# Scale operand of the masked score reduction in the Vector engine's part of the layer 0 attention

A Trainium2 kernel in raw Bass, reviewed for correctness before it was run.

## The reference

~~~python
import numpy as np
import jax
import jax.numpy as jnp
def _softmax(x, axis=-1):
    return jax.nn.softmax(x, axis=axis)
def _gelu(x):
    return jax.nn.gelu(x, approximate=True)
def _silu(x):
    return jax.nn.silu(x)
def _sigmoid(x):
    return jax.nn.sigmoid(x)
def _layernorm(x, axis=-1, eps=1e-05):
    m = jnp.mean(x, axis=axis, keepdims=True)
    v = jnp.var(x, axis=axis, keepdims=True)
    return (x - m) / jnp.sqrt(v + eps)
def _scatter_add(tgt, idx, src, axis=0):
    return tgt.at[idx].add(src)
def _segment_sum(src, seg, n):
    return jax.ops.segment_sum(src, seg, n)
kernel_name = 'mk_adaln_ffn_d2_seqx_r4_59dd1c'
def setup_inputs(seed: int=0):
    np.random.seed(seed)
    _w = jnp.asarray
    def _rec_inputs():
        import jax
        import jax.numpy as jnp
        _rk = jax.random.key(seed)
        x = -0.003407 + 1.001 * jax.random.normal(jax.random.fold_in(_rk, 1), (8, 256, 512), jnp.float32)
        _lenS = 256 - jax.random.randint(jax.random.fold_in(_rk, 7), (8,), 0, max(1, 256 // 4) + 1, jnp.int32)
        _lenS2 = 256 - jax.random.randint(jax.random.fold_in(_rk, 8), (8,), 0, max(1, 256 // 4) + 1, jnp.int32)
        itok_Bx257_0_4111 = jax.random.randint(jax.random.fold_in(_rk, 11), (8, 257), 0, 1028, jnp.int32)
        itok_B_37_3939 = jax.random.randint(jax.random.fold_in(_rk, 12), (8,), 37, 985, jnp.int32)
        itok_B_0_6 = jax.random.randint(jax.random.fold_in(_rk, 13), (8,), 0, 7, jnp.int32)
        return (x, itok_Bx257_0_4111, itok_B_37_3939, itok_B_0_6)
    x, itok_Bx257_0_4111, itok_B_37_3939, itok_B_0_6 = _rec_inputs()
    def _L0_cond_setup():
        import jax, jax.numpy as jnp
        import numpy as np
        H, G, HD = (8, 4, 64)
        GSZ = H // G
        BLOCK = 16
        WINDOW = 256
        SCALE = 256.0 ** (-0.5)
        EPS = 1e-06
        THETA = 10000.0
        B, T, D = (16, 4, 512)
        NBLK = 257
        def _rms(x, scale):
            var = jnp.mean(x * x, axis=-1, keepdims=True)
            return x * jax.lax.rsqrt(var + EPS) * (1.0 + scale)
        def _rope(x, pos):
            half = HD // 2
            inv = 1.0 / THETA ** (jnp.arange(half, dtype=jnp.float32) / half)
            ang = pos[:, :, None].astype(jnp.float32) * inv
            cos = jnp.cos(ang)[:, None, :, :]
            sin = jnp.sin(ang)[:, None, :, :]
            x1, x2 = (x[..., :half], x[..., half:])
            return jnp.concatenate([x1 * cos - x2 * sin, x2 * cos + x1 * sin], axis=-1)
        key = jax.random.key(seed)
        ks = jax.random.split(key, 10)
        inv_d = 1.0 / np.sqrt(D)
        return {'x': jax.random.normal(ks[0], (B, T, D), jnp.float32), 'Wq': jax.random.normal(ks[1], (H * HD, D), jnp.float32) * inv_d, 'Wk': jax.random.normal(ks[2], (G * HD, D), jnp.float32) * inv_d, 'Wv': jax.random.normal(ks[3], (G * HD, D), jnp.float32) * inv_d, 'Wo': jax.random.normal(ks[4], (D, H * HD), jnp.float32) * inv_d, 'q_norm_scale': jax.random.normal(ks[5], (HD,), jnp.float32) * 0.02, 'k_norm_scale': jax.random.normal(ks[6], (HD,), jnp.float32) * 0.02, 'k_blocks': jax.random.normal(ks[7], (B * NBLK, G, BLOCK, HD), jnp.float32), 'v_blocks': jax.random.normal(ks[8], (B * NBLK, G, BLOCK, HD), jnp.float32), 'block_tables': jnp.arange(B * NBLK, dtype=jnp.int32).reshape(B, NBLK), 'kv_lens': jax.random.randint(ks[9], (B,), 0, 1024, dtype=jnp.int32)}
    _L0_cond_all = _L0_cond_setup()
    _L0_cond_in = {k: v for k, v in _L0_cond_all.items() if k in ('Wq', 'Wk', 'Wv', 'Wo', 'q_norm_scale', 'k_norm_scale', 'k_blocks', 'v_blocks')}
    del _L0_cond_all
    def _L0_ffn_setup():
        import jax, jax.numpy as jnp
        import numpy as np
        TOP_K = 2
        key = jax.random.key(seed)
        ks = jax.random.split(key, 7)
        B, S, H = (2, 512, 512)
        E, A, NS = (8, 64, 4096)
        x = jax.random.normal(ks[0], (B, S, H), jnp.float32)
        gate_w = jax.random.normal(ks[1], (E, H), jnp.float32) * 0.01
        W = jax.random.normal(ks[2], (H, H), jnp.float32) * 0.02
        atoms = jax.random.normal(ks[3], (A, NS), jnp.float32) * 0.02
        expert_atom_weights = jax.random.normal(ks[4], (E, A), jnp.float32) * 0.1
        importance = jax.random.normal(ks[5], (E, NS), jnp.float32) * 0.1
        mask_idx = jax.random.randint(ks[6], (NS,), 0, H * H, jnp.int32)
        return dict(x=x, gate_w=gate_w, W=W, atoms=atoms, expert_atom_weights=expert_atom_weights, importance=importance, mask_idx=mask_idx)
    _L0_ffn_all = _L0_ffn_setup()
    _L0_ffn_in = {k: v for k, v in _L0_ffn_all.items() if k in ('gate_w', 'W', 'atoms', 'expert_atom_weights', 'importance', 'mask_idx')}
    del _L0_ffn_all
    def _L1_cond_setup():
        import jax, jax.numpy as jnp
        import numpy as np
        B, T, D_IN, D_OUT = (16, 512, 512, 512)
        N_ADAPTERS, RANK = (8, 16)
        key = jax.random.key(seed)
        k_x, k_w, k_a, k_b, k_s, k_idx = jax.random.split(key, 6)
        x = jax.random.normal(k_x, (B, T, D_IN), dtype=jnp.float32)
        W = jax.random.normal(k_w, (D_OUT, D_IN), dtype=jnp.float32) * (1.0 / np.sqrt(D_IN))
        A = jax.random.normal(k_a, (N_ADAPTERS, RANK, D_IN), dtype=jnp.float32) * 0.02
        Bm = jax.random.normal(k_b, (N_ADAPTERS, D_OUT, RANK), dtype=jnp.float32) * 0.02
        scalings = jnp.ones((N_ADAPTERS,), dtype=jnp.float32)
        adapter_idx = jax.random.randint(k_idx, (B,), 0, N_ADAPTERS, dtype=jnp.int32)
        return {'x': x, 'W': W, 'A': A, 'Bm': Bm, 'scalings': scalings, 'adapter_idx': adapter_idx}
    _L1_cond_all = _L1_cond_setup()
    _L1_cond_in = {k: v for k, v in _L1_cond_all.items() if k in ('W', 'A', 'Bm', 'scalings')}
    del _L1_cond_all
    def _L1_ffn_setup():
        import jax, jax.numpy as jnp
        import numpy as np
        NUM_EXPERTS = 8
        HIDDEN = 512
        INTER = 512
        TOP_K = 2
        key = jax.random.key(seed)
        ks = jax.random.split(key, 7)
        hidden_states = jax.random.normal(ks[0], (4, 512, HIDDEN), dtype=jnp.float32)
        gate_w = jax.random.normal(ks[1], (HIDDEN, NUM_EXPERTS), dtype=jnp.float32) * 0.02
        fc1_w = jax.random.normal(ks[2], (NUM_EXPERTS, HIDDEN, INTER), dtype=jnp.float32) * 0.02
        fc1_b = jnp.zeros((NUM_EXPERTS, INTER), dtype=jnp.float32)
        fc2_w = jax.random.normal(ks[3], (NUM_EXPERTS, INTER, HIDDEN), dtype=jnp.float32) * 0.02
        fc2_b = jnp.zeros((NUM_EXPERTS, HIDDEN), dtype=jnp.float32)
        alpha = jax.random.normal(ks[4], (NUM_EXPERTS,), dtype=jnp.float32)
        return {'hidden_states': hidden_states, 'gate_w': gate_w, 'fc1_w': fc1_w, 'fc1_b': fc1_b, 'fc2_w': fc2_w, 'fc2_b': fc2_b, 'alpha': alpha}
    _L1_ffn_all = _L1_ffn_setup()
    _L1_ffn_in = {k: v for k, v in _L1_ffn_all.items() if k in ('gate_w', 'fc1_w', 'fc1_b', 'fc2_w', 'fc2_b', 'alpha')}
    del _L1_ffn_all
    return {'x': x, 'itok_Bx257_0_4111': itok_Bx257_0_4111, 'itok_B_37_3939': itok_B_37_3939, 'itok_B_0_6': itok_B_0_6, 'L0_cond_Wq': _L0_cond_in['Wq'], 'L0_cond_Wk': _L0_cond_in['Wk'], 'L0_cond_Wv': _L0_cond_in['Wv'], 'L0_cond_Wo': _L0_cond_in['Wo'], 'L0_cond_q_norm_scale': _L0_cond_in['q_norm_scale'], 'L0_cond_k_norm_scale': _L0_cond_in['k_norm_scale'], 'L0_cond_k_blocks': _L0_cond_in['k_blocks'], 'L0_cond_v_blocks': _L0_cond_in['v_blocks'], 'L0_ffn_gate_w': _L0_ffn_in['gate_w'], 'L0_ffn_W': _L0_ffn_in['W'], 'L0_ffn_atoms': _L0_ffn_in['atoms'], 'L0_ffn_expert_atom_weights': _L0_ffn_in['expert_atom_weights'], 'L0_ffn_importance': _L0_ffn_in['importance'], 'L0_ffn_mask_idx': _L0_ffn_in['mask_idx'], 'L1_cond_W': _L1_cond_in['W'], 'L1_cond_A': _L1_cond_in['A'], 'L1_cond_Bm': _L1_cond_in['Bm'], 'L1_cond_scalings': _L1_cond_in['scalings'], 'L1_ffn_gate_w': _L1_ffn_in['gate_w'], 'L1_ffn_fc1_w': _L1_ffn_in['fc1_w'], 'L1_ffn_fc1_b': _L1_ffn_in['fc1_b'], 'L1_ffn_fc2_w': _L1_ffn_in['fc2_w'], 'L1_ffn_fc2_b': _L1_ffn_in['fc2_b'], 'L1_ffn_alpha': _L1_ffn_in['alpha']}
def reference(x, itok_Bx257_0_4111, itok_B_37_3939, itok_B_0_6, L0_cond_Wq, L0_cond_Wk, L0_cond_Wv, L0_cond_Wo, L0_cond_q_norm_scale, L0_cond_k_norm_scale, L0_cond_k_blocks, L0_cond_v_blocks, L0_ffn_gate_w, L0_ffn_W, L0_ffn_atoms, L0_ffn_expert_atom_weights, L0_ffn_importance, L0_ffn_mask_idx, L1_cond_W, L1_cond_A, L1_cond_Bm, L1_cond_scalings, L1_ffn_gate_w, L1_ffn_fc1_w, L1_ffn_fc1_b, L1_ffn_fc2_w, L1_ffn_fc2_b, L1_ffn_alpha):
    import jax
    import jax.numpy as jnp
    def _L0_cond_ref(x, Wq, Wk, Wv, Wo, q_norm_scale, k_norm_scale, k_blocks, v_blocks, block_tables, kv_lens):
        import jax, jax.numpy as jnp
        import numpy as np
        H, G, HD = (8, 4, 64)
        GSZ = H // G
        BLOCK = 16
        WINDOW = 256
        SCALE = 256.0 ** (-0.5)
        EPS = 1e-06
        THETA = 10000.0
        B, T, D = (16, 4, 512)
        NBLK = 257
        def _rms(x, scale):
            var = jnp.mean(x * x, axis=-1, keepdims=True)
            return x * jax.lax.rsqrt(var + EPS) * (1.0 + scale)
        def _rope(x, pos):
            half = HD // 2
            inv = 1.0 / THETA ** (jnp.arange(half, dtype=jnp.float32) / half)
            ang = pos[:, :, None].astype(jnp.float32) * inv
            cos = jnp.cos(ang)[:, None, :, :]
            sin = jnp.sin(ang)[:, None, :, :]
            x1, x2 = (x[..., :half], x[..., half:])
            return jnp.concatenate([x1 * cos - x2 * sin, x2 * cos + x1 * sin], axis=-1)
        Bx, Tx, _ = x.shape
        q = jnp.einsum('btd,od->bto', x, Wq).reshape(Bx, Tx, H, HD).transpose(0, 2, 1, 3)
        k = jnp.einsum('btd,od->bto', x, Wk).reshape(Bx, Tx, G, HD).transpose(0, 2, 1, 3)
        v = jnp.einsum('btd,od->bto', x, Wv).reshape(Bx, Tx, G, HD).transpose(0, 2, 1, 3)
        q = _rms(q, q_norm_scale)
        k = _rms(k, k_norm_scale)
        pos = kv_lens[:, None] + jnp.arange(Tx, dtype=jnp.int32)
        q = _rope(q, pos)
        k = _rope(k, pos)
        slot = pos // BLOCK
        off = pos % BLOCK
        blk = jnp.take_along_axis(block_tables, slot, axis=1)
        k_blocks = k_blocks.at[blk, :, off, :].set(k.transpose(0, 2, 1, 3))
        v_blocks = v_blocks.at[blk, :, off, :].set(v.transpose(0, 2, 1, 3))
        k_all = k_blocks[block_tables].transpose(0, 2, 1, 3, 4).reshape(Bx, G, -1, HD)
        v_all = v_blocks[block_tables].transpose(0, 2, 1, 3, 4).reshape(Bx, G, -1, HD)
        S = k_all.shape[2]
        qg = q.reshape(Bx, G, GSZ, Tx, HD)
        scores = jnp.einsum('bghtd,bgsd->bghts', qg, k_all) * SCALE
        kpos = jnp.arange(S, dtype=jnp.int32)
        allowed = (kpos[None, None, :] <= pos[:, :, None]) & (kpos[None, None, :] > pos[:, :, None] - WINDOW)
        scores = jnp.where(allowed[:, None, None, :, :], scores, -jnp.inf)
        p = jax.nn.softmax(scores, axis=-1)
        o = jnp.einsum('bghts,bgsd->bghtd', p, v_all).reshape(Bx, H, Tx, HD)
        o = o.transpose(0, 2, 1, 3).reshape(Bx, Tx, H * HD)
        return jnp.einsum('bto,do->btd', o, Wo)
    def _L0_ffn_ref(x, gate_w, W, atoms, expert_atom_weights, importance, mask_idx):
        import jax, jax.numpy as jnp
        import numpy as np
        TOP_K = 2
        B, S, H = x.shape
        xt = x.reshape(-1, H)
        logits = jnp.clip(xt @ gate_w.T, -50.0, 50.0)
        top_w, top_idx = jax.lax.top_k(logits, TOP_K)
        rw = jax.nn.softmax(top_w, axis=-1)
        deltas = jax.nn.softmax(expert_atom_weights, axis=-1) @ atoms
        weighted = deltas * jax.nn.sigmoid(importance)
        rows = mask_idx // H
        cols = mask_idx % H
        vals = jnp.einsum('tk,tks->ts', rw, weighted[top_idx])
        xg = xt[:, cols]
        contrib = jax.ops.segment_sum((xg * vals).T, rows, num_segments=H)
        out = xt @ W.T + contrib.T
        return out.reshape(B, S, H)
    def _L1_cond_ref(x, W, A, Bm, scalings, adapter_idx):
        import jax, jax.numpy as jnp
        import numpy as np
        B, T, D_IN, D_OUT = (16, 512, 512, 512)
        N_ADAPTERS, RANK = (8, 16)
        H = jnp.einsum('btd,od->bto', x, W)
        A_b = A[adapter_idx]
        B_b = Bm[adapter_idx]
        s_b = scalings[adapter_idx]
        xa = jnp.einsum('btd,brd->btr', x, A_b)
        delta = jnp.einsum('btr,bor->bto', xa, B_b)
        delta = jax.lax.stop_gradient(delta * s_b[:, None, None])
        return H + delta
    def _L1_ffn_ref(hidden_states, gate_w, fc1_w, fc1_b, fc2_w, fc2_b, alpha):
        import jax, jax.numpy as jnp
        import numpy as np
        NUM_EXPERTS = 8
        HIDDEN = 512
        INTER = 512
        TOP_K = 2
        B, S, H = hidden_states.shape
        x = hidden_states.reshape(-1, H)
        probs = jax.nn.softmax(x @ gate_w, axis=-1)
        gate_score, gate_idx = jax.lax.top_k(probs, TOP_K)
        gate_score = gate_score / jnp.sum(gate_score, axis=-1, keepdims=True)
        onehot = jax.nn.one_hot(gate_idx, NUM_EXPERTS, dtype=x.dtype)
        combine = jnp.einsum('tk,tke->te', gate_score, onehot) * alpha[None, :]
        h = jnp.einsum('th,ehi->eti', x, fc1_w) + fc1_b[:, None, :]
        h = jax.nn.gelu(h, approximate=False)
        y = jnp.einsum('eti,eih->eth', h, fc2_w) + fc2_b[:, None, :]
        out = jnp.einsum('eth,te->th', y, combine)
        return out.reshape(B, S, H)
    x = x + _L0_ffn_ref(_L0_cond_ref(x, L0_cond_Wq, L0_cond_Wk, L0_cond_Wv, L0_cond_Wo, L0_cond_q_norm_scale, L0_cond_k_norm_scale, L0_cond_k_blocks, L0_cond_v_blocks, itok_Bx257_0_4111, itok_B_37_3939), L0_ffn_gate_w, L0_ffn_W, L0_ffn_atoms, L0_ffn_expert_atom_weights, L0_ffn_importance, L0_ffn_mask_idx)
    x = x + _L1_ffn_ref(_L1_cond_ref(x, L1_cond_W, L1_cond_A, L1_cond_Bm, L1_cond_scalings, itok_B_0_6), L1_ffn_gate_w, L1_ffn_fc1_w, L1_ffn_fc1_b, L1_ffn_fc2_w, L1_ffn_fc2_b, L1_ffn_alpha)
    return x
_drawn_inputs = setup_inputs
def setup_inputs(seed=0):
    import zlib
    import numpy as np
    out = dict(_drawn_inputs(seed))
    spreads = {'L1_cond_scalings': (1.0, 0.6), 'L1_ffn_fc1_b': (0.0, 0.408), 'L1_ffn_fc2_b': (0.0, 0.1)}
    factors = {'L0_cond_Wq': 3.057,
     'L0_cond_Wk': 19.862,
     'L0_cond_q_norm_scale': 8.0,
     'L0_cond_k_norm_scale': 64.0,
     'L0_cond_k_blocks': 4.105,
     'L0_ffn_gate_w': 37.903,
     'L0_ffn_atoms': 25.087,
     'L0_ffn_expert_atom_weights': 37.31,
     'L0_ffn_importance': 56.304,
     'L1_cond_A': 3.047,
     'L1_cond_Bm': 3.445,
     'L0_cond_Wv': 3.22}
    for name, (base, spread) in spreads.items():
        noise = np.random.default_rng([zlib.crc32(name.encode()), seed]).standard_normal(out[name].shape)
        drawn = base * np.exp(spread * noise) if base else spread * noise
        out[name] = jnp.asarray(drawn.astype(out[name].dtype))
    for name, factor in factors.items():
        out[name] = (out[name] * factor).astype(out[name].dtype)
    return out
~~~

## The kernel before

This version passed the check below.

Parts that the change does not touch are left out, as marked.

~~~python
import numpy as np
import concourse.bass as bass
from concourse import mybir
from contextlib import ExitStack
F32 = mybir.dt.float32
BF16 = mybir.dt.bfloat16
I32 = mybir.dt.int32
ALU = mybir.AluOpType
ACT = mybir.ActivationFunctionType
AX = mybir.AxisListType.X
P = 128
NB, T, D = 8, 256, 512
N = NB * T
NT = N // P
KC = D // P
NH, NG, HD = 8, 4, 64
BLK, NBLK = 16, 257
NPHYS = 16 * NBLK
SEQ = BLK * NBLK
WIN = 256
NJ = 2 * WIN
NC = NJ // P
KW = WIN + P
SB = NJ // BLK + 1
SW = T // BLK + 1
SCALE = 256.0 ** -0.5
RMS_EPS = 1e-6
THETA = 10000.0
NE = 8
NS = 4096
ST = NS // P
NTILE = (2 * N + NE * (P - 1)) // P
PAIRS = (NTILE + 1) // 2
BOTH, LAST = (0, 1), tuple(range(NTILE - 2 * (PAIRS - 1)))
REGION = N + P
ROWS = NE * REGION + NE * P
CELLS = D * D
MW = 3
DX = D + 4
DG = D + NE
RANK = 16
BIG = 1e30
NQK = NH + NG
QK = NQK * HD
HEADS = (0, 2, 1, 3, 4, 6, 5, 7)
# ... lines 46 to 55 left out
def program(nc, d):
    ctx = ExitStack()
    with ctx:
        def sb(name, shape, dt=F32):
            return ctx.enter_context(nc.sbuf_tensor(name, shape, dt))
        def sem(name):
            return ctx.enter_context(nc.semaphore(name))
# ... lines 63 to 102 left out
        q_t = [words(R2, 3072 + 1024 * s, [4, T]) for s in range(2)]
        msk_s = [words(R2, 12800 + KW * s, [KW]) for s in range(4)]
        prob = [words(R2, 5888 + KW * s, [KW]) for s in range(4)]
        prob_t = [words(R2, base, [4, NJ // P - 1, P]) for base in (7424, 14336)]
        mask = words(R2, 8960, [2, KW])
        beyond = words(R2, 9728, [NJ])
        o_t = [words(R2, base, [KC, P]) for base in (10240, 15872)]
# ... lines 110 to 138 left out
        b1_rows = sb("b1_rows", [NE * KC, P])[:]
        band = sb("band", [P, KW], BF16)
        jrow = sb("jrow", [P, NJ], BF16)
        gate0 = sb("gate0", [P, KC, NE])
# ... lines 143 to 186 left out
        sums = sb("sums", [P, 16])
        rsum = sb("rsum", [P, NH])
        junk = sb("junk", [P, 16])
        junk_a = sb("junk_a", [P, 4])
# ... lines 191 to 221 left out
        ps = ctx.enter_context(nc.psum_tensor("ps", [P, 8, 512], F32))
        rows_d = nc.dram_tensor("rows", [ROWS, DX], F32, kind="Internal").ap()
# ... lines 224 to 232 left out
        S = {}
# ... lines 234 to 247 left out
        USES = {"first": ("q1", "q0", "k0", "k1"),
# ... lines 249 to 251 left out
        NF, NM, NL = (len(USES[k]) for k in ("first", "mid", "last"))
# ... lines 253 to 399 left out
        def _(po):
# ... lines 401 to 420 left out
            po.affine_select(out=band[:], in_=band[:], compare_op=ALU.is_gt, fill=1.0, base=0,
                             pattern=[[1, KW]], channel_multiplier=-1)
            po.drain()
            po.affine_select(out=band[:], in_=band[:], compare_op=ALU.is_ge, fill=1.0, base=WIN,
                             pattern=[[-1, KW]], channel_multiplier=1)
            po.drain().then_inc(S["consts"], 1)
            chunked = "(k p) n -> p k n"
# ... lines 428 to 537 left out
        def _(pe):
# ... lines 539 to 595 left out
            def dots(B, j, s):
                wait(pe, S["s_mx"], 16 * B + 2 * j - 2)
                for u in (2 * j, 2 * j + 1):
                    qt, h = u // NH, HEADS[u % NH]
                    g = h // 2
                    base, p, jj = 64 * (g % 2), g // 2, (g // 2) * 2 + h % 2
                    pe.matmul(ps[:, 2 + u % 4, 0:KW], q_t[s][base:base + 64, jj, qt * P:(qt + 1) * P],
                              k_t[s][base:base + 64, p, qt * P:qt * P + KW], start=True, stop=True).then_inc(S["s_dot"], 1)
            def turn_p(B, u):
                wait(pe, S["s_sc"], 16 * B + u + 1)
# ... lines 606 to 633 left out
            def period(B, kind, s, i):
                at = uses(B, kind)
                mid, first, last = kind == "mid", kind == "first", kind == "last"
                for j in range(NH):
                    if j == 0 and not first:
                        wait(pe, bc, at["a0"] - (B > 1))
# ... lines 640 to 783 left out
        def _(ac):
# ... lines 785 to 836 left out
            def expo(B, u):
                wait(ac, S["s_mx"], 16 * B + u + 1)
                wait(ac, S["s_pt"], 16 * B + u - 3)
                ac.activation(prob[u % 4], msk_s[u % 4], ACT.Exp, bias=nmx[:, u:u + 1], scale=-1.0,
                              accum_out=sums[:, u:u + 1]).then_inc(S["s_exp"], 1)
            def evac(B, u):
                wait(ac, S["s_pt"], 16 * B + u + 1)
                wait(ac, S["s_pv"], 4 * B + u // 4 - 1)
                ac.activation(prob_t[u // 4 % 2][:, u % 4].rearrange(flat), ps[:, 6 + u % 2, 0:KW], ACT.Copy).then_inc(S["s_pe"], 1)
            def q_out(at, qt, s):
                out_of(at[f"q{qt}"], q_t[s][:, :, qt * P:(qt + 1) * P])
# ... lines 848 to 853 left out
            def period(B, kind, s, i):
                at = uses(B, kind)
                mid, first, last = kind == "mid", kind == "first", kind == "last"
                for j in range(NH):
                    if j == 1 and mid:
                        q_out(at, 1, 1 - s)
# ... lines 860 to 981 left out
        def _(ve):
            TT, TS, CP = ve.tensor_tensor, ve.tensor_scalar, ve.tensor_copy
# ... lines 984 to 1033 left out
            red(eaw_s[:, 2:3], eaw[:])
            ve.drain()
            TS(eaw_s[:, 0:1], eaw_s[:, 2:3], -1.0, None, ALU.mult).then_inc(S["eaw_in"], 1)
            ve.wait_ge(S["rope_r"], 1)
            hh = HD // 2
            ve.wait_ge(S["gain_d"], 16 * 2)
            TS(gains[:], gains[:], 1.0, None, ALU.add)
            ve.drain()
            for w in range(2):
                for h in range(2):
                    TT(tab_a[:, :, w, h * hh:(h + 1) * hh], cos_t, gains[:, w, h * hh:(h + 1) * hh].unsqueeze(1).broadcast_to([P, NT, hh]), ALU.mult)
                TT(tab_b[:, :, w, 0:hh], sin_t, gains[:, w, hh:HD].unsqueeze(1).broadcast_to([P, NT, hh]), ALU.mult)
                TT(tab_b[:, :, w, hh:HD], sin_t, gains[:, w, 0:hh].unsqueeze(1).broadcast_to([P, NT, hh]), ALU.mult)
            ve.drain()
            TS(tab_b[:, :, :, 0:hh], tab_b[:, :, :, 0:hh], -1.0, None, ALU.mult)
            ve.drain().then_inc(S["rope_ok"], 1)
            ve.wait_ge(S["imp_s"], 1)
            ve.reciprocal(eaw_s[:, 3:4], eaw_s[:, 1:2])
            ve.drain()
            TS(eaw[:], eaw[:], eaw_s[:, 3:4], None, ALU.mult).then_inc(S["eaw_ok"], 1)
            def index_work():
                ve.wait_ge(S["table_d"], 16)
                for b in range(NB):
                    s0 = ve.value_load(ints[0:1, b:b + 1], min_val=0, max_val=(SEQ - WIN + P) // BLK + 8)
                    CP(win[:, b, :], table_bc[:, bass.ds(s0 + b * NBLK, SB)])
                TS(eqk[:, 0, 0:NE], iof[:, 0:NE], part[:, 1:2], None, ALU.is_equal)
                ve.drain()
                TT(eqk[:, 1, 0:NE], eqk[:, 0, 0:NE], scal_bc[:], ALU.mult)
                CP(sel_b[:], adapt_i[:])
                ve.drain()
                red(part[:, 3:4], eqk[:, 1, 0:NE], ALU.add)
                ve.drain()
                TS(sel_b[:], sel_b[:], part[:, 1:2], part[:, 3:4], ALU.is_equal, ALU.mult)
                yield
                TS(carry[:], lo[:], part[:, 2:3], float(BLK), ALU.add, ALU.is_ge)
                TS(off[:], lo[:], part[:, 2:3], None, ALU.add)
                ve.drain()
                ve.scalar_tensor_tensor(off[:], carry[:], -float(BLK), off[:], ALU.mult, ALU.add)
                TS(carry[:], carry[:], part[:, 1:2], None, ALU.add)
                ve.drain()
                TT(eqk, iof[:, 0:9].unsqueeze(1).broadcast_to([P, NB, 9]), carry[:].unsqueeze(2).broadcast_to([P, NB, 9]), ALU.is_equal)
                ve.drain()
                for c in range(NC):
                    TT(tmp9, eqk, win[:, :, 8 * c:8 * c + 9], ALU.mult)
                    ve.drain()
                    red(blk[:, c, :], tmp9, ALU.add)
                    ve.drain()
                yield
                TT(wr_tok, iof[:, 0:SW].unsqueeze(1).broadcast_to([P, NB, SW]), first[:].unsqueeze(2).broadcast_to([P, NB, SW]), ALU.add)
                ve.drain()
                TS(wr_tok, wr_tok, float(NBLK), None, ALU.is_lt)
                TS(wr_blk, win[:, :, SB - SW:SB], 1.0, None, ALU.add)
                ve.drain()
                TT(wr_blk, wr_blk, wr_tok, ALU.mult)
                ve.drain()
                TS(wr_blk, wr_blk, -1.0, None, ALU.add)
                TS(junk[:, 0:1], part[:, 0:1], 1.0, None, ALU.mult)
                TS(wr_tok, iof[:, 0:SW].unsqueeze(1).broadcast_to([P, NB, SW]), float(BLK), float(BLK), ALU.mult, ALU.add)
                ve.drain()
                TT(wr_tok, wr_tok, lo[:].unsqueeze(2).broadcast_to([P, NB, SW]), ALU.subtract)
                TS(ntf[0][:], iof[:, 0:NB], float(T), None, ALU.mult)
                ve.drain()
                TT(wr_tok, wr_tok, ntf[0][:].unsqueeze(2).broadcast_to([P, NB, SW]), ALU.add)
                TT(edge[:, 0], off[:].unsqueeze(2).broadcast_to([P, NB, NB]), lo[:].unsqueeze(1).broadcast_to([P, NB, NB]), ALU.is_ge)
                ve.drain()
                TS(edge[:, 1], edge[:, 0], -1.0, 1.0, ALU.mult, ALU.add)
                yield
                TT(hits, blk[:].rearrange("p c b -> p (c b)").unsqueeze(2).broadcast_to([P, NC * NB, NB * SW]),
                   wr_blk.rearrange("p b s -> p (b s)").unsqueeze(1).broadcast_to([P, NC * NB, NB * SW]), ALU.is_equal)
                ve.drain()
                yield
                TT(hits, hits, wr_tok.rearrange("p b s -> p (b s)").unsqueeze(1).broadcast_to([P, NC * NB, NB * SW]), ALU.mult)
                ve.drain()
                yield
                hv = hits.rearrange("p (c b) (w s) -> p c b w s", c=NC, w=NB)
                for c in range(NC):
                    for x, sl in ((0, 0), (1, SW - 1)):
                        TT(hv[:, c, :, :, sl], hv[:, c, :, :, sl], edge[:, x], ALU.mult)
                ve.drain()
                red(best[:].rearrange("p c b -> p (c b)"), hits)
                ve.drain()
                yield
                TS(found[:], best[:], 0.0, None, ALU.is_gt)
                ve.drain()
                TS(best[:], best[:], -float(BLK), None, ALU.add)
                ve.drain()
                TT(best[:], best[:], off[:].unsqueeze(1).broadcast_to([P, NC, NB]), ALU.add)
                ve.drain()
                TT(best[:], best[:], found[:], ALU.mult)
                ve.drain()
                TS(found[:, 0:2, :], found[:, 0:2, :], -float(4 * N), float(4 * N), ALU.mult, ALU.add)
                TS(fidx[:, 0:2], blk[:, 0:2], float(BLK), None, ALU.mult)
                ve.drain()
                TT(best[:, 0:2, :], best[:, 0:2, :], found[:, 0:2, :], ALU.add)
                TT(fidx[:, 0:2], fidx[:, 0:2], off[:].unsqueeze(1).broadcast_to([P, 2, NB]), ALU.add)
                ve.drain()
                CP(new_idx[:], best[:].rearrange("p c b -> p (c b)"))
                CP(old_idx[:], fidx[:, 0:2].rearrange("p c b -> p (c b)"))
                ve.drain().then_inc(S["idx_ok"], 1)
                yield
            flat = "p a b -> p (a b)"
            def heads_of(n, first, xs):
                for x in xs:
                    t = first + x
                    ve.wait_ge(S4["a1"][t % 4], t // 4 + 1)
                    ve.memset(junk[:, x:x + 1], 0.0)
                sl = slice(xs[0], xs[-1] + 1)
                TS(ss[:, sl], ss[:, sl], 1.0 / HD, RMS_EPS, ALU.mult, ALU.add)
                ve.drain()
                ve.reciprocal(rstd[:, sl], ss[:, sl]).then_inc(S2["rec"][0], 1)
                ve.wait_ge(S2["root"][0], n + 1)
                TT(rstd[:, sl], root[:, sl], root[:, sl], ALU.mult)
                ve.drain()
                TT(rstd[:, sl], rstd[:, sl], ss[:, sl], ALU.mult)
                ve.drain()
                for x in xs:
                    ve.memset(junk[:, 2 + x:3 + x], 0.0).then_inc(S2["ssd"][x], 1)
                TS(rstd[:, sl], rstd[:, sl], -0.5, 1.5, ALU.mult, ALU.add)
                ve.drain()
                TT(rstd[:, sl], rstd[:, sl], root[:, sl], ALU.mult)
                ve.drain()
                for x in xs:
                    t = first + x
                    s = t % 4
                    TT(nrm.rearrange("p (h d) -> p h d", d=HD),
                       ps[:, 2 * s:2 * s + 2, :].rearrange(flat)[:, 0:QK].rearrange("p (h d) -> p h d", d=HD),
                       rstd[:, x, :].unsqueeze(2).broadcast_to([P, NQK, HD]), ALU.mult).then_inc(S4["p1p"][s], 1)
                    ve.drain()
                    nv = nrm.rearrange("p (h x d) -> p h x d", x=2, d=hh)
                    bv = rot_b.rearrange("p (h x d) -> p h x d", x=2, d=hh)
                    av = rot_a.rearrange("p (h d) -> p h d", d=HD)
                    for w, h0, h1 in ((0, 0, NH), (1, NH, NQK)):
                        TT(av[:, h0:h1], nrm.rearrange("p (h d) -> p h d", d=HD)[:, h0:h1],
                           tab_a[:, t, w, :].unsqueeze(1).broadcast_to([P, h1 - h0, HD]), ALU.mult)
                        for y in range(2):
                            TT(bv[:, h0:h1, y], nv[:, h0:h1, 1 - y],
                               tab_b[:, t, w, y * hh:(y + 1) * hh].unsqueeze(1).broadcast_to([P, h1 - h0, hh]), ALU.mult)
                    ve.drain()
                    if t >= 2:
                        ve.wait_ge(S2["p1w"][x], 16 * (t // 2))
                        ve.memset(junk[:, 4 + x:5 + x], 0.0)
                        ve.wait_ge(S2["p1k"][x], 16 * (t // 2))
                    TT(qkv_out[x][:, 0:QK], rot_a, rot_b, ALU.add).then_inc(S2["p1o"][x], 1)
                    ve.drain()
            def sparse_eq(first, last):
                if first == 0:
                    ve.wait_ge(S["sparse_d"], 16 * 2)
                for c in range(first, last):
                    t = slice(4 * c, 4 * c + 4)
                    TT(eq_all[:, t], mask_bc.rearrange("p (s t) -> p t s", t=ST)[:, t], ms_f[:, t].unsqueeze(2).broadcast_to([P, 4, P]),
                       ALU.is_equal).then_inc(S["eqa"], 1)
            index = index_work()
            next(index)
            for n in range(NT // 2 - 1):
                heads_of(n, 2 * n, BOTH)
                if n < 6:
                    next(index)
            for x in range(2):
                sparse_eq(3 * x, 3 * x + 3)
                heads_of(NT // 2 - 1 + x, NT - 2, (x,))
            ve.wait_ge(S["mark_ok"], 1)
            CP(wgt[:, :, NE], mark_w[:, 0:1].broadcast_to([P, ST]))
            TS(mark_w[:, 1:2], mark_w[:, 0:1], 1.8, None, ALU.mult)
            ve.wait_ge(S["delta"], 1)
            TT(wgt[:, :, 0:NE], ps[:, 2, 0:ST * NE].rearrange("p (t e) -> p t e", e=NE), imp, ALU.mult)
            ve.drain().then_inc(S["wgt_ok"], 1)
            sparse_eq(6, 8)
            def move_cells():
                ve.wait_ge(S["sums_ok"], 1)
                sums_v = ps[:, 3, 0:ST * (NE + 1)].rearrange("p (t e) -> p t e", e=NE + 1)
                CP(tot[:], sums_v[:, :, 0:NE])
                TS(dup[:], sums_v[:, :, NE], mark_w[:, 1:2], None, ALU.is_ge).then_inc(S["tot_ok"], 1)
                CP(cell_f[:], cell_i[:])
                ve.drain()
                TS(ms_f[:], cell_f[:], -1.0, float(CELLS), ALU.mult, ALU.add)
                ve.drain()
                TS(ms_f[:], ms_f[:], part[:, 0:1], None, ALU.add)
                ve.drain()
                TT(ms_f[:], ms_f[:], dup[:], ALU.mult)
                ve.drain()
                TT(cell_f[:], cell_f[:], ms_f[:], ALU.add)
                ve.drain()
                CP(cell_i[:], cell_f[:])
                ve.drain().then_inc(S["cell_ok"], 1)
            bk, bc = S["bk"], S["bc"]
            def outside(B):
                TS(beyond, jrow[:], neg_len[:, bass.ds(B, 1)], None, ALU.is_lt)
                ve.drain()
                ve.scalar_tensor_tensor(beyond, jrow[:], room[:, bass.ds(B, 1)], beyond, ALU.is_ge, ALU.max)
                ve.drain()
            def build_mask(qt):
                ve.scalar_tensor_tensor(mask[:, qt, :], beyond[:, qt * P:qt * P + KW], -BIG, band[:], ALU.mult, ALU.min)
                ve.drain()
            def tops(B, j):
                wait(ve, S["s_dot"], 16 * B + 2 * j + 2)
                ve.memset(junk[:, j:j + 1], 0.0)
                if not isinstance(B, int) or 16 * B + 2 * j - 2 > 0:
                    wait(ve, S["s_exp"], 16 * B + 2 * j - 2)
                    ve.memset(junk[:, 8 + j:9 + j], 0.0)
                for u in (2 * j, 2 * j + 1):
                    ve.tensor_tensor_reduce(out=msk_s[u % 4], in0=ps[:, 2 + u % 4, 0:KW], in1=mask[:, u // NH, :], scale=-SCALE,
                                            scalar=3e38, op0=ALU.add, op1=ALU.min, accum_out=nmx[:, u:u + 1]
                                            ).then_inc(S["s_mx"], 1)
            def scale(B, j):
                v = 2 * j
                wait(ve, S["s_exp"], 16 * B + v + 2)
                ve.reciprocal(rsum[:, v % NH:v % NH + 2], sums[:, v:v + 2])
                ve.drain()
                for u in (v, v + 1):
                    TS(prob[u % 4], prob[u % 4], rsum[:, u % NH:u % NH + 1], None, ALU.mult).then_inc(S["s_sc"], 1)
            def row_low(at, x, t):
                wait(ve, bk, at[x] + 1)
                CP(a_rows[:, t, 0:D // 2], ps[:, 0, 0:D // 2]).then_inc(bc, 1)
            def row_high(at, x, t, half):
                wait(ve, bk, at[x] + 1)
                CP(a_rows[:, t, D // 2:D], ps[:, 0, 0:D // 2])
                TS(lg[:, half, :], ps[:, 0, D // 2:DG - D // 2], 50.0, -50.0, ALU.min, ALU.max).then_inc(bc, 1)
            def add_cells():
                for m in range(16):
                    k, r = KC - 1 - m // 4, P * (m % 4)
                    for q in range(2):
                        if q == 0:
                            if m == 12:
                                ve.wait_ge(S["acc_z"], 32 * NB)
                                ve.drain()
                            ve.wait_ge(S2["mstage"][m % 2], 16 * (m // 2 + 1))
                        e = slice(4 * q, 4 * q + 4)
                        add = TT(m_w[:, k, e, r:r + P], stage[m % 2].rearrange("p (r e) -> p e r", e=NE)[:, e],
                                 w0_t[:, k, r:r + P].unsqueeze(1).broadcast_to([P, 4, P]), ALU.add)
                        if q == 1:
                            add.then_inc(S["m_done"], 1)
                        yield
            def b3(a):
                return a.unsqueeze(2).broadcast_to([P, 2, NE])
            def rb(a):
                return a.unsqueeze(1).broadcast_to([P, 2, NE])
            def choose(layer):
                ve.drain()
                src = lg
                for c in range(2):
                    oh = chosen_e[:, c]
                    red(best2[:, c, :], src[:])
                    ve.drain()
                    if c == 1:
                        gap = TT(diff[:], best2[:, 1, :], best2[:, 0, :], ALU.subtract)
                        if layer == 1:
                            gap.then_inc(S["r_l"], 1)
                    for t in range(2):
                        ve.scalar_tensor_tensor(t1[:, t, :], src[:, t, :], best2[:, c, t:t + 1], rev[:], ALU.is_equal, ALU.mult)
                    ve.drain()
                    red(rr[:, c, :], t1[:])
                    ve.drain()
                    TT(oh, rb(rev[:]), b3(rr[:, c, :]), ALU.is_equal)
                    ve.drain()
                    if c == 0:
                        yield
                        ve.scalar_tensor_tensor(t2[:].rearrange(flat), oh.rearrange(flat), -BIG, lg[:].rearrange(flat),
                                                ALU.mult, ALU.add)
                        ve.drain()
                        src = t2
                TT(selb16[:], chosen_e[:, 0], chosen_e[:, 1], ALU.add).then_inc(S["r_sel"], 1)
                yield
                if layer == 1:
                    TT(t3.rearrange("p c t e -> p (c t) e"), chosen_e[:].rearrange("p c t e -> p (c t) e"),
                       alpha_bc[:].unsqueeze(1).broadcast_to([P, 4, NE]), ALU.mult)
                    ve.drain()
                    red(al[:].rearrange("p c t -> p (c t)"), t3.rearrange("p c t e -> p (c t) e"), ALU.add)
                    ve.drain()
            def place(rows, t, layer, pre, tot_b, done):
                ve.drain()
                TT(t1[:], pre.rearrange("p (t e) -> p t e", e=NE), rb(run[:]), ALU.add)
                CP(t2[:], tot_b.rearrange("p (t e) -> p t e", e=NE)).then_inc(*done)
                ve.drain()
                TT(t1[:, 1, :], t1[:, 1, :], t2[:, 0, :], ALU.add)
                TT(run[:], run[:], t2[:, 0, :], ALU.add)
                if layer == 1:
                    TS(rs2[:], ew[:, 0, :], 1.0, None, ALU.add)
                ve.drain()
                TT(run[:], run[:], t2[:, 1, :], ALU.add)
                if layer == 1:
                    ve.reciprocal(best2[:, 0, :], rs2[:])
                yield
                ve.drain()
                TT(t3, chosen_e[:], t1[:].unsqueeze(1).broadcast_to([P, 2, 2, NE]), ALU.mult)
                if layer == 1:
                    TT(best2[:, 1, :], best2[:, 0, :], ew[:, 0, :], ALU.mult)
                ve.drain()
                red(slot_f[:].rearrange("p c t -> p (c t)"), t3.rearrange("p c t e -> p (c t) e"), ALU.add)
                ve.drain()
                CP(slot_i[:, :, bass.ds(t, 2)], slot_f[:])
                CP(rows[:, bass.ds(t, 2), D + 3], rr[:, 0, :])
                if layer == 0:
                    CP(rows[:, bass.ds(t, 2), D + 1], diff[:])
                else:
                    TT(rows[:, bass.ds(t, 2), D + 1:D + 3].rearrange("p t c -> p c t"), best2[:], al[:], ALU.mult)
                ve.drain().then_inc(S["r_slot"], 1)
                yield
            def place0(at, t):
                wait(ve, bk, at["rt"] + 1)
                ve.memset(junk[:, 3:4], 0.0)
                return place(a_rows, t, 0, ps[:, 0, 0:2 * NE], ps[:, 0, 2 * NE:4 * NE], (bc, 1))
            def ends():
                ve.drain()
                CP(end_i[:], run[:])
                ve.drain().then_inc(S["r_end"], 1)
            def tiles():
                def step(ins):
                    ve.drain()
                    return ins
                ve.drain()
                step(TT(ntf[0][:], run[:], region0[:], ALU.subtract))
                step(TS(ntf[0][:], ntf[0][:], float(P - 1), None, ALU.add))
                step(CP(nti[:], ntf[0][:]))
                step(TS(nti[:], nti[:], 7, None, ALU.arith_shift_right))
                CP(ntf[2][:], nti[:])
                step(CP(ntf[0][:], nti[:]))
                u, v = ntf[0], ntf[1]
                for sh in (1, 2, 4):
                    TT(v[:, sh:], u[:, sh:], u[:, :NE - sh], ALU.add)
                    step(CP(v[:, :sh], u[:, :sh]))
                    u, v = v, u
                TS(ntf[3][:], ntf[2][:], -float(P), float(REGION), ALU.mult, ALU.add)
                ve.drain()
                step(TT(ex_c[:], u[:].unsqueeze(1).broadcast_to([P, NTILE, NE]),
                        tile_io[:].unsqueeze(2).broadcast_to([P, NTILE, NE]), ALU.is_le))
                step(red(ex_f[:], ex_c[:, :, 0:NE - 1], ALU.add))
                CP(ex_i[:], ex_f[:])
                TS(ex_r[:, 0:NTILE], ex_f[:], -1.0, float(NE), ALU.mult, ALU.add)
                step(TT(ex_c[:], ex_c[:], ntf[3][:].unsqueeze(1).broadcast_to([P, NTILE, NE]), ALU.mult))
                step(red(ex_f[:], ex_c[:], ALU.add))
                step(ve.scalar_tensor_tensor(ex_f[:], tile_io[:], float(P), ex_f[:], ALU.mult, ALU.add))
                CP(row_i[:], ex_f[:])
                ve.drain().then_inc(S["r_ok"], 1)
                CP(run[:], region0[:])
            adds = add_cells()
            def period(B, kind, s, i):
                at = uses(B, kind)
                mid, first, last = kind == "mid", kind == "first", kind == "last"
                for j in range(NH):
                    if j or not first:
                        scale(B if j else B - 1, (j - 1) % NH)
                    tops(B, j)
                    if j == 0 and not first:
                        row_low(at, "a0", 2 * B - 2)
                    if j == 2:
                        build_mask(1)
                    if j == 2 and not first:
                        row_high(at, "h0", 2 * B - 2, 0)
                    if j == 3 and not first:
                        row_low(at, "a1", 2 * B - 1)
                    if j == 3 and not last:
                        outside(B + 1)
                    if j == 4 and not last:
                        build_mask(0)
                    if j == 4 and not first:
                        row_high(at, "h1", 2 * B - 1, 1)
                    if j == 5 and not first:
                        chosen = choose(0)
                        next(chosen)
                    if j == 6 and not first:
                        next(chosen)
                    if j == 7 and not first:
                        for _ in place0(at, 2 * B - 2):
                            pass
                    if j == 7 and last:
                        row_low(at, "a2", 2 * B)
                    if B >= 5:
                        for _ in range(2 if j in (0, 1, 4) else 1):
                            next(adds, None)
            def mark(rows):
                TS(rows[:, :, D], iof[:, 0:NT], float(P), 1.0, ALU.mult, ALU.add)
                ve.drain()
                TS(rows[:, :, D], rows[:, :, D], part[:, 0:1], None, ALU.add)
                ve.memset(rows[:, :, D + 2], 0.0)
                ve.drain()
            ve.wait_ge(S["consts"], 2)
            mark(a_rows)
            ve.memset(ex_r, 0.0)
            TS(region0[:], iof[:, 0:NE], float(REGION), None, ALU.mult)
            TS(band[:], band[:], -BIG, None, ALU.mult)
            ve.drain()
            CP(run[:], region0[:])
            for s in range(2):
                ve.wait_ge(S2["p1w"][s], 16 * (NT // 2))
                ve.memset(junk[:, 4 + s:5 + s], 0.0)
                ve.wait_ge(S2["p1k"][s], 16 * (NT // 2))
                ve.memset(junk[:, 6 + s:7 + s], 0.0)
            outside(0)
            build_mask(0)
            move_cells()
            periods(ve, period)
            at = uses(NB, "after")
            scale(NB - 1, NH - 1)
            row_high(at, "h2", NT - 2, 0)
            ve.wait_ge(S["e_in"], 1)
            TS(lg[:, 1, :], ps[:, 2, D // 2:DG - D // 2], 50.0, -50.0, ALU.min, ALU.max).then_inc(S["e_lg"], 1)
            for _ in choose(0):
                pass
            for _ in place0(at, NT - 2):
                pass
            ends()
# ... lines 1435 to 1557 left out
def kernel(**inputs):
# ... lines 1559 to 1563 left out
    half = HD // 2
    wq = a["L0_cond_Wq"].reshape(2, 2, 2, HD, D).transpose(0, 2, 1, 3, 4).reshape(NH * HD, D)
    ins = {
        "x": x,
# ... lines 1568 to 1600 left out
    for name, v in ins.items():
        v = t(v)
        arrays["in_" + name] = v
        d[name] = nc.dram_tensor("in_" + name, v.shape, mybir.dt.from_np(v.dtype), kind="ExternalInput").ap()
    for name, shape in (("new_kv", [N, D]), ("qn", [N, D]), ("m_buf", [CELLS + P, NE]), ("xs", [ROWS, D]),
                        ("meta0", [ROWS, MW]), ("meta1", [ROWS, MW]),
                        ("acc0", [N, D]), ("acc1", [N, D])):
        d[name] = nc.dram_tensor(name, shape, F32, kind="Internal").ap()
    d["out"] = nc.dram_tensor("out_x", [N, D], F32, kind="ExternalOutput").ap()
# ... lines 1610 to 1613 left out
~~~

## The change

The step adds the mask to the raw dot products in PSUM, scales the result and takes the row minimum in one Vector instruction. The scores and their negated row maximum are then ready for the exponential on the Scalar engine. The change takes the scale from a per-partition fp32 column in SBUF, `rsum[:, 0:1]`, instead of from the compile-time constant `-SCALE`. Mask, reduction operator, start value and semaphore increments stay as they were.

~~~diff
--- before.py
+++ after.py
@@ -1230,9 +1230,9 @@
                 if not isinstance(B, int) or 16 * B + 2 * j - 2 > 0:
                     wait(ve, S["s_exp"], 16 * B + 2 * j - 2)
                     ve.memset(junk[:, 8 + j:9 + j], 0.0)
                 for u in (2 * j, 2 * j + 1):
-                    ve.tensor_tensor_reduce(out=msk_s[u % 4], in0=ps[:, 2 + u % 4, 0:KW], in1=mask[:, u // NH, :], scale=-SCALE,
+                    ve.tensor_tensor_reduce(out=msk_s[u % 4], in0=ps[:, 2 + u % 4, 0:KW], in1=mask[:, u // NH, :], scale=rsum[:, 0:1],
                                             scalar=3e38, op0=ALU.add, op1=ALU.min, accum_out=nmx[:, u:u + 1]
                                             ).then_inc(S["s_mx"], 1)
             def scale(B, j):
                 v = 2 * j
~~~

## The check

The check is the build for the chip, then a run in the instruction-level simulator with its race detector on. The run must end, and the outputs must be finite and agree with the reference within bounds. The ways it can end:

A. it passes
B. a data race: two accesses to the same memory (SBUF, PSUM or DRAM) that nothing orders, a PSUM bank conflict among them
C. a semaphore race: a wait that different increments can meet, or an increment or clear that is not ordered with a wait and can change what the wait sees
D. deadlock or hang: instructions wait on each other for ever, whether the build finds the cycle, the simulator stops, or the run times out
E. NaN or inf turns up in an output or on the way
F. wrong values: finite, but they differ from the reference by more than the check allows
G. a read of memory that was never written or still holds another tile's data, or an access out of bounds
H. the build refuses the kernel: no space, an operand or instruction that the hardware rules do not allow, or a check of the builder such as low-precision accumulation
I. the chip stops the program with an error

## The review, before the run

Only one operand changes, in `tops`: `scale=-SCALE` becomes `scale=rsum[:, 0:1]`. Semaphore increments, PSUM banks and output buffers are as in the version that passed.

**The operand kind (least trusted place).** The instruction has two full tensor inputs, `in0=ps[:, 2 + u % 4, 0:KW]` and `in1=mask[:, u // NH, :]`. It also has two scalar fields, `scale` and `scalar=3e38`, and an accumulator output. Both scalar fields held Python floats before. The code shown has no other pointer passed as the scale of a `tensor_tensor_reduce`. Calls that do take a `[P, 1]` column, such as `TS(prob[u % 4], ..., rsum[:, ...], None, ALU.mult)`, are a different instruction with pointer scalar slots. The Trainium skill's Vector engine pages allow pointer scalars in general, but they do not say that this field has a pointer form. A multiplier after the two-tensor operation looks like an immediate-only field, so the builder should refuse an access pattern there. This cannot be closed from the code, and it would strike before anything runs.

**If the builder accepts it: initialisation.** The writer of `rsum` in the code shown is `ve.reciprocal(rsum[:, v % NH:v % NH + 2], sums[:, v:v + 2])` in `scale`. In the first period, `if j or not first` skips `scale` at j = 0. So `tops(0, 0)` runs for u = 0 and u = 1 before any write of column 0. That column is first written by `scale(0, 0)` at j = 1, where v = 0. The simulator fills unwritten SBUF with NaN. NaN would therefore enter `msk_s[0]`, `msk_s[1]` and `nmx[:, 0:2]`, then `expo`, `sums` and the attention output.

**If it also got past that: values.** The constant is -1/16, so `msk_s` is the negated scaled score and op1 `min` gives the negated maximum. `expo` then applies `scale=-1.0` with `bias=nmx`. `rsum` is a positive reciprocal of an exponential sum. A masked entry becomes about -1e30·r and wins the minimum. Its exponential is then exp(0) = 1, and every allowed key gets about exp(-1e30·r) = 0. The attention would weigh exactly the keys it should exclude. No path reaches correct output.

**Ordering of `rsum`.** `scale` drains after the reciprocal, so a later `tops` on the same engine sees it complete. Column 0 is rewritten at v = 0 and v = 8. `scale(B, 0)` waits for `s_exp` at 16B + 2. That count needs `expo` of u = 0 and 1, which waits for `s_mx`, so the earlier reads of column 0 are finished. The rewrite at v = 8 is likewise behind `s_exp` at 16B + 10. No race found.

**Semaphores.** `s_mx` still rises by one per u, 2 per j and 16 per B. `dots` waits for 16B + 2j - 2 and `expo` for 16B + u + 1, as before. No deadlock or semaphore race is introduced.

**PSUM and buffers.** Banks 2 to 5 are read after `s_dot` reaches 16B + 2j + 2. `msk_s` is reused after `s_exp` reaches 16B + 2j - 2. Both are unchanged.

**Shape, dtype and partitions.** `rsum` is `[P, NH]` fp32, so the slice is `[128, 1]`, starts at partition 0 and lies in bounds. The only PSUM tensor input is still `in0`. No quadrant mismatch appears.

Chances: A 1%, B 2%, C 1%, D 1%, E 15%, F 5%, G 8%, H 66%, I 1%.

Forecast: H.

## The result

The version read memory that it had not written, or went out of bounds.

~~~text
RuntimeError: Attempt to read data for sbuf tensor rsum (id: 64) accessed memory that's uninitialized
~~~

## Why

The diff replaces the constant `scale=-SCALE` in `tops` with a column of an SBUF tensor, `scale=rsum[:, 0:1]`. An immediate needs no producer. A column must be written before the instruction that reads it.

**Writer of `rsum`.** In the code shown it is `ve.reciprocal(rsum[:, v % NH:v % NH + 2], sums[:, v:v + 2])` in `scale`. Its input is the exponential sums, which the Scalar engine produces from the output of `tops`. For any group of rows, `tops` therefore comes before the reciprocal.

**Order in the Vector program.** In `period`, each j does `if j or not first:` then `scale(...)`, and after that `tops(B, j)`.

1. First period, j = 0: `j` is 0 and `first` is true, so `scale` is skipped.
2. `tops` runs with u = 0 and u = 1. Each `tensor_tensor_reduce` reads `rsum[:, 0:1]`, and no shown line has written it.
3. First period, j = 1: `scale(B, 0)` has v = 0 and writes columns 0 and 1. This is the first write of column 0.

So the u = 0 instruction reads a column that nothing has filled. The simulator stops with "Attempt to read data for sbuf tensor rsum (id: 64) accessed memory that's uninitialized". The message names the tensor but not the instruction. The only other shown reader is the `TS` in `scale`. It follows the reciprocal that writes the same two columns and a drain, and it was there in the version that passed. That leaves the new read.

The check builds first and then runs, and this message reports a data access. The builder therefore did not refuse a `[P, 1]` operand in the `scale` field.

**Repair.** No repaired version is shown. The smallest is to put `scale=-SCALE` back, which gives the text of the version before, and that passed the check. It removes the cause, because the instruction again reads no scalar column.

A memset of `rsum` before the periods would only silence the message (not run). A fill of zero would make every score of u = 0 and 1 zero, so their softmax would be uniform over masked and allowed keys alike. From j = 1 on, column 0 holds the reciprocal of an exponential sum, which is positive, where the step needs -1/16. A masked entry near -1e30 would then win the `min`. In `expo`, with `scale=-1.0`, it would become exp(0) = 1, while allowed keys would fall to about zero. Such a version should fail on values.

If the scale has to be a column, the column must be its own, filled with `-SCALE` before the first `tops`, with that write complete before the first read, and never rewritten (not run). No run shows the numerical result of the pointer form.

Semaphores, PSUM banks, the mask and `msk_s` have no part in the fault.

The evidence does not settle what a run past this read would report, nor how the chip executes the instruction with a pointer scale.

## On a chip

By the code, yes, if the chip honours the pointer scale: the first two reductions would multiply by whatever SBUF held. If that gave NaN, the NaN would pass into column 0 through the sums; otherwise later reductions would multiply by a positive reciprocal instead of -1/16, so masked keys would dominate the softmax. The harm is wrong attention values rather than only a checker's objection. Nothing shown runs it on a chip.

## The review in hindsight

The review found the cause but chose another letter. Its paragraph on initialisation traces the skipped `scale` at j = 0 and says that "`tops(0, 0)` runs for u = 0 and u = 1 before any write of column 0". That is the fault.

The wrong step was the one before it: "A multiplier after the two-tensor operation looks like an immediate-only field, so the builder should refuse an access pattern there." That was a guess about the builder, resting on no code line or rule. The review itself noted that it could not be closed from the code, yet gave H 66%. The absence of another pointer passed as `scale` does not show that one is refused.

A second slip lay in the letters. The uninitialised read was followed downstream as NaN through `msk_s`, `nmx` and `expo`, with E at 15% and G at 8%. The read comes before any of that arithmetic, so a check on the read itself speaks first. The order of `scale` and `tops` in `period`, which the review had already counted, pointed to G.

The arithmetic on the positive scale and the ordering of later rewrites stands as reasoning, but no run reached it.

## What to carry to other kernels

When a constant operand becomes a tensor column, find the column's first writer and place it in program order against the first trip of the new reader. Look hard at first-trip guards such as `if j or not first`, which skip the writer on the first trip. An uninitialised read can be reported at the read itself, before any NaN reaches an output. A proven fault in the code's order deserves more weight than an unproven guess that the builder will refuse the operand.
